# A change to a kernel

A Trainium2 kernel in Tile for eight cores. Each change is traced through the code before it is run; then its result is given, and at the end why.

## The inputs

From the reference program:

~~~python
kernel_name = 'mk_conv_attn_hybrid_d2_conv_nchw512_r2_86bd14'
~~~

The reference program's inputs, by name, type and shape, before any split over the cores:

~~~text
x: bfloat16 [4, 256, 32, 32]
L0_conv_norm_gamma: bfloat16 [256]
L0_conv_norm_beta: bfloat16 [256]
L0_conv_wq: bfloat16 [256, 256]
L0_conv_bq: bfloat16 [256]
L0_conv_wk: bfloat16 [256, 256]
L0_conv_bk: bfloat16 [256]
L0_conv_wv: bfloat16 [256, 256]
L0_conv_bv: bfloat16 [256]
L0_conv_wp: bfloat16 [256, 256]
L0_conv_bp: bfloat16 [256]
L1_attn_q_w: bfloat16 [256, 256]
L1_attn_k_w: bfloat16 [256, 256]
L1_attn_v_w: bfloat16 [256, 256]
L1_attn_o_w: bfloat16 [256, 256]
L1_attn_gate_w: bfloat16 [512, 256]
L1_attn_up_w: bfloat16 [512, 256]
L1_attn_down_w: bfloat16 [256, 512]
L1_attn_norm1_w: bfloat16 [256]
L1_attn_norm2_w: bfloat16 [256]
L1_ffn_gate_w: bfloat16 [8, 256]
L1_ffn_w1: bfloat16 [8, 1024, 256]
L1_ffn_b1: bfloat16 [8, 1024]
L1_ffn_w2: bfloat16 [8, 256, 1024]
L1_ffn_b2: bfloat16 [8, 256]
~~~

## The kernel

This version passes the check below. Parts that the changes do not touch are left out, as marked.

~~~python
import numpy as np
import concourse.bass as bass
import concourse.tile as tile
from concourse import mybir
from concourse.libnrt import (
    TRN2_NUM_CORES_PER_NODE as NODE,
    PhysicalAddress,
    get_dma_mask_from_physical,
    logical_to_physical_core_id,
)
F32 = mybir.dt.float32
F16 = mybir.dt.float16
BF16 = mybir.dt.bfloat16
I32 = mybir.dt.int32
NTL = 15
NOV = NTL - 8
U32 = mybir.dt.uint32
ALU = mybir.AluOpType
ACTF = mybir.ActivationFunctionType
AX = mybir.AxisListType
P = 128
MX = 1.0 - 1e-5
EPS32 = 1.1920928955078125e-07
QK_MAX = 1.05
EK_MIN = 0.8
def input_shard_spec():
    return {
        "x": (("core_a", "core_b"), None, None, None),
        "L1_attn_q_w": (("core_a", "core_b", "hbm"), None),
# ... lines 30 to 38 left out
def kernel(tc, ins, outs):
# ... lines 40 to 42 left out
    from contextlib import ExitStack
    ident_np = np.eye(P, dtype=np.float32)
    grp_np = np.zeros((P, P), np.float32)
    for i in range(P):
        grp_np[i, (i // 8) * 8:(i // 8) * 8 + 8] = 1.0 / 8
    vis_np = np.zeros((2, P, 4), np.float32)
    for c in range(2):
        for s in range(4):
            vis_np[c, :, s] = (c + s) & 1
    ident_d = nc.inline_tensor(ident_np, name="ident_d")
    grp_d = nc.inline_tensor(grp_np, name="grp_d")
    vis_d = nc.inline_tensor(vis_np, name="vis_d")
    with ExitStack() as st:
        sb = st.enter_context(tc.sbuf_pool(name="sb", bufs=1))
        psctx = ExitStack()
        ps = psctx.enter_context(tc.psum_pool(name="ps", bufs=1))
        sactx = ExitStack()
        pool = {"cur": sactx.enter_context(tc.sbuf_pool(name="sbA", bufs=1))}
        KEEP = {"vis", "ident_f", "ident", "identb", "ones", "one8", "tri", "iota8", "iotaj", "iotas", "iotan", "dl", "thr", "tokid",
                "mhalf", "xm", "i8f", "wk_", "r4", "r4i", "b1T", "w_b2", "wmgT", "t1", "mv1", "every"}
        def T(shape, dt=F32, name=None, tag=None, bufs=None):
            kw = {}
            if bufs is not None:
                kw["bufs"] = bufs
            return (sb if name in KEEP else pool["cur"]).tile(shape, dt, name=name, tag=tag or name, **kw)
        def PA(shape, dt=F32, name="pa"):
            return ps.tile(shape, dt, name=name, tag="pa", bufs=2)
        def PB(shape, dt=F32, name="pb"):
            return ps.tile(shape, dt, name=name, tag="pb", bufs=2)
        def PW(shape, dt=F32, name="pw"):
            return ps.tile(shape, dt, name=name, tag="pw", bufs=2)
        def p2p(arm):
            first = arm.logical - arm.logical % 8
            me = arm.pa.phys
            def send(cl, dst, src, sem, to):
                there = logical_to_physical_core_id(first + to, arm.node_id_4, trn_type="TRN2")
                pa = PhysicalAddress.from_phys(there, node_id=arm.node_id_4)
                mask = get_dma_mask_from_physical(me, there)
                cl.remote_dma(dst, src, remote_sem=sem, pid=pa.pnc, routing_id=pa.rid, dma_engine_mask=mask)
                return bin(mask).count("1")
            return arm.logical % 8, send
        pid = nc.partition_id()
        c_idx = pid % 2
# ... lines 86 to 91 left out
        def load_col(name, eng):
            t = T([P, 2], BF16, "c_" + name)
            with nc.allow_non_contiguous_dma(reason="tiny"):
                eng.dma_start(out=t[:], in_=ins[name].rearrange("(r p) -> p r", p=P), allow_slow_non_contiguous=True)
            return t
        def load_row(name):
            t = T([1, 256], BF16, "r_" + name)
            nc.gpsimd.dma_start(out=t[:], in_=ins[name].rearrange("(a b) -> a b", a=1))
            return t
        def load_w(name, rows, cols, eng, src=None, tag=None):
            t = T([P, rows // P, cols], BF16, "w_" + name, tag=tag)
            s = ins[name] if src is None else src
            eng.dma_start(out=t[:], in_=s.rearrange("(r p) c -> p r c", p=P))
            return t
        grp = T([P, P], F32, "grp")
        nc.scalar.dma_start(out=grp[:], in_=grp_d[:, :])
        ident_f = T([P, P], F32, "ident_f")
        nc.scalar.dma_start(out=ident_f[:], in_=ident_d[:, :])
        gamma = load_col("L0_conv_norm_gamma", nc.scalar)
        beta = load_col("L0_conv_norm_beta", nc.scalar)
# ... lines 112 to 117 left out
        mhalf = T([P, 16], F32, "mhalf")
        nc.gpsimd.memset(mhalf[:], -0.5)
        bp_row = load_row("L0_conv_bp")
        vis = T([P, 4], F32, "vis")
# ... lines 122 to 138 left out
        b2_sb = T([8, 256], BF16, "w_b2")
# ... lines 140 to 170 left out
        for src, dst, eng in ((xsb, xo, nc.gpsimd), (hn, hno, nc.vector)):
# ... lines 172 to 175 left out
        identb = T([P, P], BF16, "identb")
        nc.vector.tensor_copy(identb[:], ident_f[:])
        ident = T([P, P], F16, "ident")
# ... lines 179 to 183 left out
        ones = T([P, P], F16, "ones")
        nc.vector.memset(ones[:], 1.0)
        one8 = T([P, 8], F32, "one8")
        nc.vector.memset(one8[:], 1.0)
        tri = T([P, P], F16, "tri")
# ... lines 189 to 191 left out
        iota8 = T([P, 8], F32, "iota8")
        nc.gpsimd.iota(iota8[:], pattern=[[1, 8]], base=0, channel_multiplier=0, allow_small_or_imprecise_dtypes=True)
        iotaj = T([P, NOV], F32, "iotaj")
        nc.gpsimd.iota(iotaj[:], pattern=[[1, NOV]], base=0, channel_multiplier=0, allow_small_or_imprecise_dtypes=True)
        iotan = T([P, P], F16, "iotan")
        nc.gpsimd.iota(iotan[:], pattern=[[1, P]], base=-1024, channel_multiplier=0, allow_small_or_imprecise_dtypes=True)
        iotas = T([P, NOV * P], F16, "iotas")
        nc.gpsimd.iota(iotas[:], pattern=[[1, NOV * P]], base=0, channel_multiplier=0, allow_small_or_imprecise_dtypes=True)
        thr = T([P, 4], F32, "thr")
        nc.gpsimd.iota(thr[:], pattern=[[P, 4]], base=0, channel_multiplier=0, allow_small_or_imprecise_dtypes=True)
        tokid = T([P, 4], F32, "tokid")
        nc.gpsimd.iota(tokid[:], pattern=[[P, 4]], base=0, channel_multiplier=1, allow_small_or_imprecise_dtypes=True)
        evac_flip = [0]
        evac_last = [None]
        def evac(dst, src):
            evac_flip[0] ^= 1
            if evac_flip[0]:
                evac_last[0] = nc.vector.tensor_copy(dst, src)
            else:
                evac_last[0] = nc.scalar.copy(dst, src)
        def transpose_w(src, R, C, dst, alloc=None):
            per = max(1, 8 // R)
            for c0 in range(0, C, per):
                n = min(per, C - c0)
                pt = (alloc or PW)([P, n, R * P], BF16, "ptw")
                for i in range(n):
                    for r in range(R):
                        nc.tensor.transpose(pt[:, i, r * P:(r + 1) * P], src[:, r, (c0 + i) * P:(c0 + i + 1) * P], identb[:])
                evac(dst[:, c0:c0 + n], pt[:])
        wpT = T([P, 2, 256], F16, "wpT")
        transpose_w(wp0, 2, 2, wpT, PB)
        WT = T([P, 2, 256], F16, "WT")
# ... lines 224 to 228 left out
        AT = T([P, 2, 256], F16, "AT")
# ... lines 230 to 255 left out
        wall = T([P, 8, 640], F16, "wall")
        with tc.collective(replica_groups=groups, shared_outs=[wall[:]], sems=1, stream="ws") as cc_:
            (recv,) = cc_.sems
            cc_.remote_dma_broadcast_einops(wall[:], wown[:], remote_sem=recv, repeat="R p f -> S p R f")
            cc_.wait_inc(recv, 16, acquire=[wall[:]])
        wat = [wall[:, :, d * P:(d + 1) * P].rearrange("p r (w c) -> p w r c", w=4) for d in range(2)]
        wgu = T([P, 2, 2, 512], F16, "wgu")
# ... lines 263 to 295 left out
        def conv_score(s):
            pS = conv_ps[s] = PA([P, 1024])
            for hf in range(2):
                for ck in range(2):
                    nc.tensor.matmul(pS[:, hf * 512:(hf + 1) * 512], qp[:, ck, s * P:(s + 1) * P], hn[:, ck, hf * 512:(hf + 1) * 512], start=(ck == 0), stop=(ck == 1))
        def conv_softmax(s):
            pS = conv_ps.pop(s)
            nm = T([P, 1], F32, "nm", bufs=2)
            nc.vector.tensor_reduce(nm[:], pS[:], AX.X, ALU.max, negate=True)
            pe_ = T([P, 1024], F16, "pexp", bufs=3)
            den = T([P, 1], F32, "den", bufs=4)
            nc.scalar.activation(pe_[:], pS[:], ACTF.Exp, bias=nm[:], accum_out=den[:])
            conv_sm[s] = pe_, den
        def conv_tr(s):
            pe_ = conv_sm[s][0]
            pT = PB([P, 8, P], F16, "pT")
            for j in range(8):
                nc.tensor.transpose(pT[:, j], pe_[:, j * P:(j + 1) * P], ident[:])
            pTs = T([P, 8, P], F16, "pTs", bufs=2)
            nc.vector.tensor_copy(pTs[:], pT[:])
            conv_tr_[s] = pTs
# ... lines 317 to 382 left out
        wmgT = T([P, 2, 8], F16, "wmgT")
# ... lines 384 to 436 left out
        KV = 1024 + 4 * 264
# ... lines 438 to 476 left out
        tc.add_manual_dep(op.ins, vlast.ins.name, mybir.DependencyInfo(mybir.DependencyClass.Sync, mybir.DependencyReason.DATA))
        tc.add_manual_dep(op.ins, klast.ins.name, mybir.DependencyInfo(mybir.DependencyClass.Sync, mybir.DependencyReason.DATA))
# ... lines 479 to 484 left out
        psctx = ExitStack()
        ps = psctx.enter_context(tc.psum_pool(name="psB", bufs=1, reuse_waits="tile"))
        def PC(shape, dt=F32, name="pc"):
            return ps.tile(shape, dt, name=name, tag="pc", bufs=4)
        ln = T([P, 4, 256], F32, "ln", tag="g7")
        for s in range(4):
            op = nc.vector.tensor_scalar(ln[:, s], t0[:, s], mvt[:, s, 0:1], rr[:, 0, s:s + 1], ALU.subtract, ALU.mult)
            tc.add_manual_dep(op.ins, vlast.ins.name, mybir.DependencyInfo(mybir.DependencyClass.NoSync, mybir.DependencyReason.DATA))
# ... lines 493 to 499 left out
        h2T = T([P, 2, 512], F16, "h2T", tag="chan", bufs=2)
        x1 = T([P, 4, 256], F32, "x1", tag="g1")
        y1 = T([P, 4, 256], F32, "y1", tag="g3")
# ... lines 503 to 506 left out
        def oproj_slot(s):
            bank = PC([P, 512], F32, "ob")
            p1 = bank[:, 0:128].bitcast(F16)
            po = bank[:, 128:384]
            p2 = bank[:, 384:512].bitcast(F16)
            for d in range(2):
                nc.tensor.transpose(p1[:, d * P:(d + 1) * P], att[:, s, d * P:(d + 1) * P], ident[:])
            nc.vector.tensor_copy(aT[:, :, s * P:(s + 1) * P], p1.rearrange("p (d t) -> p d t", d=2))
            for d in range(2):
                nc.tensor.matmul(po, aT[:, d, s * P:(s + 1) * P], wat[d][:, 3], start=(d == 0), stop=(d == 1), skip_group_check=True)
            nc.vector.tensor_add(x1[:, s], po, ln[:, s])
            jk = T([P, 512], F32, "junk", bufs=3)
            nc.scalar.activation(jk[:, :256], x1[:, s], ACTF.Square, accum_out=ss2[:, s:s + 1])
            nc.vector.tensor_scalar(r3[:, s:s + 1], ss2[:, s:s + 1], 1.0 / 256, EPS32, ALU.mult, ALU.add)
            nc.scalar.activation(r3[:, s:s + 1], r3[:, s:s + 1], ACTF.Ln)
            r3_exp.append(nc.scalar.activation(r3[:, s:s + 1], r3[:, s:s + 1], ACTF.Exp, scale=-0.5))
            nc.vector.scalar_tensor_tensor(h2[:, s], x1[:, s], r3[:, s:s + 1], w2b[:], ALU.mult, ALU.mult)
            nc.gpsimd.tensor_add(y1[:, s], x1[:, s], t0[:, s])
            for d in range(2):
                nc.tensor.transpose(p2[:, d * P:(d + 1) * P], h2[:, s, d * P:(d + 1) * P], ident[:])
            nc.vector.tensor_copy(h2T[:, :, s * P:(s + 1) * P], p2.rearrange("p (d t) -> p d t", d=2))
        def exact_attention():
            kvs2 = (kv_own, kv_oth)
            hmask = T([P, 4], F32, "hmask")
            nc.vector.memset(hmask[:], 0.0)
            for hh in range(4):
                nc.vector.memset(hmask[32 * hh:32 * hh + 32, hh:hh + 1], 1.0)
            lim = T([P, 2, 4], F32, "lim")
            nc.vector.tensor_copy(lim[:, 0], tokid[:])
            nc.vector.scalar_tensor_tensor(lim[:, 1], vis[:], float(P), thr[:], ALU.mult, ALU.add)
            nc.vector.tensor_scalar(lim[:, 1], lim[:, 1], -0.5, None, ALU.add)
            with tc.For_i(0, 2) as d:
                kd = T([P, 2, 512], F16, "kd", tag="hno")
                ksq = T([P, 2, 512], F32, "ksq", tag="vraw")
                vd = T([P, 2, 4, P], F16, "vd", tag="qp")
                for a, t in enumerate(kvs2):
                    nc.vector.tensor_copy(kd[:, a], t[:, bass.ds(d * 512, 512)])
                    v4 = t[:, 1024:].rearrange("p (s h d) -> p s h d", s=4, h=8)[:, :, bass.ds(d * 4, 4)]
                    rek = T([P, 4, 4], F32, "rek", bufs=2)
                    nc.vector.reciprocal(rek[:], v4[:, :, :, 32])
                    nc.vector.tensor_mul(vd[:, a].rearrange("p s (h d) -> p s h d", h=4), v4[:, :, :, 0:32], rek[:].unsqueeze(3).to_broadcast([P, 4, 4, 32]))
                nc.vector.tensor_mul(ksq[:], kd[:], kd[:])
                with tc.For_i(0, 4) as s:
                    qc = T([P, P], F16, "qc", tag="halfq")
                    nc.vector.tensor_copy(qc[:], qT[:].rearrange("p d t -> p (d t)")[:, bass.ds(d * 512 + s * P, P)])
                    msk = T([P, 2, 512], F32, "msk", tag="w_L1_ffn_w2")
                    for a in range(2):
                        nc.vector.tensor_scalar(msk[:, a], iotas[:, 0:512], lim[:, a, bass.ds(s, 1)], -1e30, ALU.is_gt, ALU.mult)
                    with tc.For_i(0, 4) as hh:
                        qh = T([P, P], F16, "qh")
                        nc.vector.tensor_scalar(qh[:], qc[:], hmask[:, bass.ds(hh, 1)], None, ALU.mult)
                        half = T([P, P], F32, "halfneg")
                        nc.vector.tensor_scalar(half[:], hmask[:, bass.ds(hh, 1)].to_broadcast([P, P]), -0.5, None, ALU.mult)
                        vh = T([P, 2, 4, 32], F16, "vh")
                        for a in range(2):
                            nc.vector.tensor_copy(vh[:, a], vd[:, a, :, bass.ds(hh * 32, 32)])
                        pS = PA([P, 2, 512])
                        for a in range(2):
                            nc.tensor.matmul(pS[:, a], qh[:], kd[:, a], start=True, stop=False, skip_group_check=True)
                            nc.tensor.matmul(pS[:, a], half[:], ksq[:, a], start=False, stop=True, skip_group_check=True)
                        Sx = T([P, 2, 512], F32, "Sx", tag="qkraw")
                        nc.vector.tensor_add(Sx[:], pS[:], msk[:])
                        nmx = T([P, 1], F32, "nmx", bufs=2)
                        nc.vector.tensor_reduce(nmx[:], Sx[:], AX.XY, ALU.max, negate=True)
                        nc.vector.tensor_scalar(nmx[:], nmx[:], esc, None, ALU.mult)
                        ex = T([P, 2, 512], F16, "ex", tag="pexp", bufs=3)
                        dn = T([P, 1], F32, "dn", bufs=2)
                        nc.scalar.activation(ex[:], Sx[:], ACTF.Exp, scale=esc, bias=nmx[:], accum_out=dn[:])
                        pT = PC([P, 2, 4, P], F16, "pTx")
                        for a in range(2):
                            for sk in range(4):
                                nc.tensor.transpose(pT[:, a, sk], ex[:, a, sk * P:(sk + 1) * P], ident[:])
                        eT = T([P, 2, 4, P], F16, "eT", tag="pTs", bufs=2)
                        nc.vector.tensor_copy(eT[:], pT[:])
                        po = PC([P, 32], F32, "pox")
                        for a in range(2):
                            for sk in range(4):
                                nc.tensor.matmul(po[:], eT[:, a, sk], vh[:, a, sk], start=(a == 0 and sk == 0), stop=(a == 1 and sk == 3))
                        nc.vector.reciprocal(dn[:], dn[:])
                        nc.vector.tensor_scalar(att[:].rearrange("p a b -> p (a b)")[:, bass.ds(s * 256 + d * P + hh * 32, 32)], po[:], dn[:], None, ALU.mult)
        units = []
        for srci in range(2):
            for sk in range(4):
                for hl in ((0, 1), (2, 3), (4, 5), (6, 7)) if sk < 2 else ((0, 4, 1, 5), (2, 6, 3, 7)):
                    units.append((srci, sk, hl))
        kvs = (kv_own, kv_oth)
        scores = {}
        def score(u):
# ... lines 595 to 597 left out
            kT = kvs[srci][:, 0:1024].rearrange("p (d t) -> p d t", d=2)
            pS = PA([P, nh, 1024 // nh])
            half = nh // 2
            for i in range(half):
                for k in (i, i + half):
                    hd = hl[k]
                    d, hh = hd // 4, hd % 4
                    nc.tensor.matmul(pS[:, k, 0:n], kT[32 * hh:32 * hh + 32, d, sk * P:(sk + 1) * P], qT[32 * hh:32 * hh + 32, d, sk * P:512], start=True, stop=True, skip_group_check=True)
            scores[u] = pS
        safe = T([P, 40], F16, "safe")
        qk2 = T([P, 4, 2], F32, "qk2")
        op = nc.gpsimd.tensor_mul(qk2[:], g[:], g[:])
        tc.add_manual_dep(op.ins, vlast_pool.ins.name, mybir.DependencyInfo(mybir.DependencyClass.NoSync, mybir.DependencyReason.DATA))
        nc.gpsimd.tensor_mul(qk2[:], qk2[:], ss[:])
        nc.gpsimd.tensor_scalar(safe[:, 0:8], qk2[:].rearrange("p a b -> p (a b)"), QK_MAX, None, ALU.is_le)
        nc.gpsimd.tensor_scalar(safe[:, 8:40], kv_oth[:, 1024:].rearrange("p (s d) -> p s d", d=33)[:, :, 32], EK_MIN, None, ALU.is_ge)
        nsafe = T([P, 1], F32, "nsafe")
        unsafe = T([P, 1], I32, "unsafe")
        score(0)
        score(1)
        for u, (srci, sk, hl) in enumerate(units):
            n = (4 - sk) * P
            nh = len(hl)
            vv = kvs[srci][:, 1024:].rearrange("p (s h d) -> p s h d", s=4, h=8)
            pS = scores.pop(u)
            pe2 = T([P, nh, 1024 // nh], F16, "pe2", bufs=4)
            nc.scalar.activation(pe2[:, :, 0:n], pS[:, :, 0:n], ACTF.Exp, scale=esc)
            if u + 2 < len(units):
                score(u + 2)
            if srci == 0:
                nc.vector.tensor_mul(pe2[:, :, 0:P], pe2[:, :, 0:P], trim[:].unsqueeze(1).to_broadcast([P, nh, P]))
            else:
                nc.vector.tensor_scalar(pe2[:, :, 0:P], pe2[:, :, 0:P], vis[:, sk:sk + 1], None, ALU.mult)
            for s in list(range(sk + 1, 4)) + [sk]:
                for i, hd in enumerate(hl):
                    last = srci == 1 and sk == s and hd == 7
                    nc.tensor.matmul(acc[s][:, hd], pe2[:, i, (s - sk) * P:(s - sk + 1) * P], vv[:, sk, hd], start=first[s], stop=last, skip_group_check=True)
                    first[s] = False
            if srci == 1 and hl[-1] == 7:
                if sk == 0:
                    nc.tensor.matmul(accs[0][:, 264:304], ones[:], safe[:], start=False, stop=True, skip_group_check=True)
                    nc.vector.tensor_reduce(nsafe[:], accs[0][:, 264:304], AX.X, ALU.add)
                    nc.vector.tensor_scalar(unsafe[:], nsafe[:], 40.0 * P - 0.5, None, ALU.is_lt)
                nc.vector.reciprocal(rd[:, sk], acc[sk][:, :, 32])
                nc.vector.tensor_mul(att[:, sk].rearrange("p (h d) -> p h d", h=8), acc[sk][:, :, 0:32], rd[:, sk].unsqueeze(2).to_broadcast([P, 8, 32]))
                oproj_slot(sk)
        viol = nc.values_load(unsafe[0:1, 0:1], engines=[mybir.EngineType.PE, mybir.EngineType.Activation, mybir.EngineType.DVE, mybir.EngineType.Pool, mybir.EngineType.SP], min_val=0, max_val=1)
        with tc.If(viol > 0, preferred_fallthrough_block=False, name="rowmax"):
            exact_attention()
            for s in range(4):
                oproj_slot(s)
        pre = nc.scalar.preload_act_table_set("silu_and_others")
        tc.add_manual_dep(pre.ins, r3_exp[-1].ins.name, mybir.DependencyInfo(mybir.DependencyClass.NoSync, mybir.DependencyReason.DATA))
        act = T([P, 4, 512], F16, "act", tag="g2")
        for f in range(4):
            pgu = PA([P, 2, 512])
            for i in range(2):
                for d in range(2):
                    nc.tensor.matmul(pgu[:, i], wgu[:, i, d, f * P:(f + 1) * P], h2T[:, d], start=(d == 0), stop=(d == 1))
            sg = T([P, 512], F32, "sg", tag="junk", bufs=3)
            silu = nc.scalar.activation(sg[:], pgu[:, 0], ACTF.Silu)
            nc.vector.tensor_mul(act[:, f], sg[:], pgu[:, 1])
        pre = nc.scalar.preload_act_table_set("natural_log_exp_and_others")
        tc.add_manual_dep(pre.ins, silu.ins.name, mybir.DependencyInfo(mybir.DependencyClass.NoSync, mybir.DependencyReason.DATA))
        t1 = T([P, 4, 256], F32, "t1")
        mv1 = T([P, 4, 2], F32, "mv1")
        r4 = T([P, 4], F32, "r4")
        r4i = T([P, 4], F32, "r4i")
        nmr4 = T([P, 4], F32, "nmr4")
        xm = T([P, 4, 256], F16, "xm")
        for s in range(4):
            pd = PC([P, 256])
            for f in range(4):
                nc.tensor.matmul(pd[:], act[:, f, s * P:(s + 1) * P], wall[:, :, 512 + 32 * f:544 + 32 * f], start=(f == 0), stop=(f == 3))
            nc.vector.tensor_add(t1[:, s], pd[:], y1[:, s])
            st6 = T([P, 6], F32, "st6", bufs=2)
            nc.vector.bn_stats(st6[:], t1[:, s])
            nc.vector.bn_aggr(mv1[:, s], st6[:])
            nc.vector.tensor_scalar(r4i[:, s:s + 1], mv1[:, s, 1:2], 1e-5, None, ALU.add)
            nc.scalar.activation(r4[:, s:s + 1], r4i[:, s:s + 1], ACTF.Ln)
            nc.scalar.activation(r4[:, s:s + 1], r4[:, s:s + 1], ACTF.Exp, scale=-0.5)
            nc.vector.scalar_tensor_tensor(nmr4[:, s:s + 1], mv1[:, s, 0:1], -1.0, r4[:, s:s + 1], ALU.mult, ALU.mult)
            nc.scalar.activation(xm[:, s], t1[:, s], ACTF.Identity, bias=nmr4[:, s:s + 1], scale=r4[:, s:s + 1])
        def to_chan(src, name):
            dst = T([P, 2, 512], F16, name, tag="chan", bufs=2)
            for d in range(2):
                pt = PC([P, 512], F16, "ptc")
                for s in range(4):
                    nc.tensor.transpose(pt[:, s * P:(s + 1) * P], src[:, s, d * P:(d + 1) * P], ident[:])
                evac(dst[:, d], pt[:])
            return dst
        xmT = to_chan(xm, "xmT")
        lg = T([P, 4, 8], F32, "lg")
        plg = PC([P, 4, 8])
        for s in range(4):
            for d in range(2):
                nc.tensor.matmul(plg[:, s], xmT[:, d, s * P:(s + 1) * P], wmgT[:, d], start=(d == 0), stop=(d == 1))
        nc.vector.tensor_copy(lg[:], plg[:])
        m8 = T([P, 4, 8], F32, "m8")
        i8 = T([P, 4, 8], U32, "i8")
        for s in range(4):
            nc.vector.max(m8[:, s], lg[:, s])
            nc.vector.max_index(i8[:, s], m8[:, s], lg[:, s])
        i8f = T([P, 4, 2], F32, "i8f")
        nc.vector.tensor_copy(i8f[:], i8[:, :, 0:2])
        dl = T([P, 4], F32, "dl")
        psctx.close()
        ps = st.enter_context(tc.psum_pool(name="ps2", bufs=1, reuse_waits="tile"))
        sactx.close()
        pool["cur"] = st.enter_context(tc.sbuf_pool(name="sbM", bufs=1, reuse_waits="tile"))
        o_nat = T([P, 8, 2, 512], BF16, "o_nat")
        nc.gpsimd.memset(o_nat[:].rearrange("p a b c -> p (a b c)").bitcast(F32), 0.0)
        def PB(shape, dt=F32, name="pb"):
            return ps.tile(shape, dt, name=name, tag="pb", bufs=3)
        oh = T([P, 4, 2, 8], F32, "oh")
        sel = T([P, 4, 8], F16, "sel")
        nc.vector.tensor_tensor(oh[:], iota8[:].unsqueeze(1).unsqueeze(1).to_broadcast([P, 4, 2, 8]), i8f[:].unsqueeze(3).to_broadcast([P, 4, 2, 8]), ALU.is_equal)
        nc.vector.tensor_add(sel[:], oh[:, :, 0], oh[:, :, 1])
        prk = PB([P, 5, 8])
        for t in range(4):
            nc.tensor.matmul(prk[:, t], tri[:], sel[:, t], start=True, stop=(t == 0), skip_group_check=True)
            for t2 in range(t):
                nc.tensor.matmul(prk[:, t], ones[:], sel[:, t2], start=False, stop=(t2 == t - 1), skip_group_check=True)
        for t in range(4):
            nc.tensor.matmul(prk[:, 4], ones[:], sel[:, t], start=(t == 0), stop=(t == 3), skip_group_check=True)
        nc.vector.tensor_sub(dl[:], m8[:, :, 0], m8[:, :, 1])
        eop = nc.scalar.activation(dl[:], dl[:], ACTF.Exp, scale=-1.0)
        pre = nc.scalar.preload_act_table_set("gelu_and_others")
        tc.add_manual_dep(pre.ins, eop.ins.name, mybir.DependencyInfo(mybir.DependencyClass.NoSync, mybir.DependencyReason.DATA))
        wk_ = T([P, 4, 2], F32, "wk_")
        dp = T([P, 4], F32, "dp")
        rkS = T([P, 4, 8], F32, "rkS")
        nc.vector.scalar_tensor_tensor(rkS[:], sel[:], -1024.0, prk[:, 0:4], ALU.mult, ALU.add)
        S = T([P, 4, NTL * P], F16, "S")
        CH = [(0, P), (P, P), (2 * P, 2 * P), (4 * P, 4 * P), (8 * P, 4 * P), (12 * P, 3 * P)]
        def build_S(ci, ts=range(4)):
            c0, n = CH[ci]
            for t in ts:
                if c0 < 8 * P:
                    for e in range(c0 // P, (c0 + n) // P):
                        nc.vector.tensor_scalar(S[:, t, e * P:(e + 1) * P], iotan[:], rkS[:, t, e:e + 1], None, ALU.is_equal)
                    continue
                o0 = c0 - 8 * P
                sb_ = T([P, 512], F16, "Sb", bufs=2)
                nc.vector.tensor_scalar(sb_[:, :n], iotas[:, o0:o0 + n], pos[:, t, 1:2], None, ALU.is_equal)
                nc.vector.tensor_scalar(S[:, t, c0:c0 + n], iotas[:, o0:o0 + n], pos[:, t, 0:1], None, ALU.is_equal)
                nc.vector.tensor_add(S[:, t, c0:c0 + n], S[:, t, c0:c0 + n], sb_[:, :n])
        build_S(0)
        R9 = T([P, 4, 9], F16, "R9")
        nc.vector.tensor_copy(R9[:, :, 0:1], tokid[:].unsqueeze(2))
        nc.vector.tensor_scalar(dp[:], dl[:], 1.0, None, ALU.add)
        nc.vector.reciprocal(wk_[:, :, 0], dp[:])
        nc.vector.tensor_mul(wk_[:, :, 1], dl[:], wk_[:, :, 0])
        tmpc = T([P, 4, 2, 8], F32, "tmpc")
        comb = T([P, 4, 8], F32, "comb")
        nc.vector.tensor_mul(tmpc[:], oh[:], wk_[:].unsqueeze(3).to_broadcast([P, 4, 2, 8]))
        nc.vector.tensor_add(comb[:], tmpc[:, :, 0], tmpc[:, :, 1])
        nc.vector.tensor_copy(R9[:, :, 1:9], comb[:])
        pos = T([P, 4, 2], F32, "pos")
        ohj = T([P, NOV, 8], F32, "ohj")
        eji = T([P, NOV], I32, "eji")
        ntot = T([P, 1], I32, "ntot")
        cnt = T([P, 5, 8], F32, "cnt")
        nc.vector.tensor_copy(cnt[:], prk[:])
        def overflow():
            cg = T([P, 8, 3], F32, "cg")
            nc.vector.tensor_tensor(cg[:], cnt[:, 4].unsqueeze(2).to_broadcast([P, 8, 3]), thr[:, 1:4].unsqueeze(1).to_broadcast([P, 8, 3]), ALU.is_gt)
            nt = T([P, 8], F32, "nt")
            nc.vector.tensor_reduce(nt[:], cg[:], AX.X, ALU.add)
            end = T([P, 8], F32, "end")
            nc.vector.tensor_tensor_scan(end[:], one8[:], nt[:], 0.0, ALU.mult, ALU.add)
            nc.vector.tensor_copy(ntot[:], end[:, 7:8])
            ij = iotaj[:].unsqueeze(2).to_broadcast([P, NOV, 8])
            le2 = T([P, NOV, 8], F32, "le2")
            nc.vector.tensor_tensor(le2[:], ij, end[:].unsqueeze(1).to_broadcast([P, NOV, 8]), ALU.is_ge)
            ej = T([P, NOV], F32, "ej")
            nc.vector.tensor_reduce(ej[:], le2[:], AX.X, ALU.add)
            nc.vector.tensor_scalar(eji[:], ej[:], 7.0, None, ALU.min)
            base = T([P, 8], F32, "base")
            nc.vector.tensor_sub(base[:], end[:], nt[:])
            none = T([P, 4, 8], F32, "none")
            nc.vector.tensor_scalar(none[:], cnt[:, 0:4], float(P) - 0.5, -4096.0, ALU.is_lt, ALU.mult)
            nc.vector.tensor_add(none[:], none[:], cnt[:, 0:4])
            z = T([P, 4, 8], F32, "z")
            nc.vector.tensor_scalar(base[:], base[:], -1.0, None, ALU.add)
            nc.vector.scalar_tensor_tensor(z[:], base[:].unsqueeze(1).to_broadcast([P, 4, 8]), float(P), none[:], ALU.mult, ALU.add)
            ohz = T([P, 4, 2, 8], F32, "ohz")
            nc.vector.tensor_mul(ohz[:], oh[:], z[:].unsqueeze(2).to_broadcast([P, 4, 2, 8]))
            nc.vector.tensor_reduce(pos[:], ohz[:], AX.X, ALU.add)
            nc.vector.tensor_scalar(base[:], base[:], 1.0, None, ALU.add)
            nc.vector.tensor_tensor(ohj[:], ij, base[:].unsqueeze(1).to_broadcast([P, NOV, 8]), ALU.is_ge)
            nc.vector.tensor_sub(ohj[:], ohj[:], le2[:])
        t1h = T([P, 4, 256], F16, "t1h", tag="tok16", bufs=2)
        nc.scalar.copy(t1h[:], t1[:])
        combT = T([8, 4, P], F16, "combT")
        pct = ps.tile([8, 4, P], F32, name="pct", tag="pb", bufs=3)
        for s in range(4):
            nc.tensor.transpose(pct[:, s], comb[:, s], ident_f[:])
        nc.scalar.copy(combT[:], pct[:])
        oacc = [ps.tile([P, 512], F32, name="oacc%d" % d, tag="oacc%d" % d, bufs=1) for d in range(2)]
        for d in range(2):
            nc.tensor.matmul(oacc[d][:], b2_sb[:, d * P:(d + 1) * P], combT[:].rearrange("p s t -> p (s t)"), start=True, stop=False, skip_group_check=True)
            for s in range(4):
                nc.tensor.matmul(oacc[d][:, s * P:(s + 1) * P], t1h[:, s, d * P:(d + 1) * P], ident[:], start=False, stop=False, skip_group_check=True)
        b1g = T([P, NOV, 8], F32, "b1g")
        def build_b1(j):
            evp = nc.gpsimd.value_load(eji[0:1, j:j + 1], min_val=0, max_val=7)
            nc.gpsimd.tensor_copy(b1g[:, j], b1T[:, bass.ds(evp * 8, 8)])
        C = T([P, NTL, 512], F16, "C", tag="g6c")
        xs = {}
        def gather(ci):
            c0, n = CH[ci]
            px = [PB([P, 512], F32, "pxs") for _ in range(2)]
            xt = T([P, 2, 512], F16, "xst", bufs=3)
            for d in range(2):
                for t in range(4):
                    nc.tensor.matmul(px[d][:, :n], xm[:, t, d * P:(d + 1) * P], S[:, t, c0:c0 + n], start=(t == 0), stop=(t == 3))
                if ci == 0:
                    evac(xt[:, d, :n], px[d][:, :n])
                else:
                    nc.vector.tensor_copy(xt[:, d, :n], px[d][:, :n])
            nt_ = n // P
            pg = PB([P, 4, 9], F32, "pG")
            for i in range(nt_):
                for t in range(4):
                    nc.tensor.matmul(pg[:, i], S[:, t, c0 + i * P:c0 + (i + 1) * P], R9[:, t], start=(t == 0), stop=(t == 3), skip_group_check=True)
            j0 = c0 // P
            for i in range(nt_):
                xs[j0 + i] = (xt, i)
            return pg, nt_, j0
        def slots(pg, nt_, j0):
            G = T([P, 4, 9], F32, "G", bufs=2)
            nc.vector.tensor_copy(G[:, :nt_], pg[:, :nt_])
            if j0 >= 8:
                gm = T([P, 4, 8], F32, "gm", bufs=2)
                nc.vector.tensor_mul(gm[:, :nt_], G[:, :nt_, 1:9], ohj[:, j0 - 8:j0 - 8 + nt_])
                ws = T([P, 4], F32, "ws", bufs=2)
                nc.vector.tensor_reduce(ws[:, :nt_], gm[:, :nt_], AX.X, ALU.add)
            for i in range(nt_):
                wcol = ws[:, i:i + 1] if j0 >= 8 else G[:, i, 1 + j0 + i:2 + j0 + i]
                nc.vector.tensor_scalar(C[:, j0 + i], iotas[:, 0:512], G[:, i, 0:1], wcol, ALU.is_equal, ALU.mult)
        def weights(j, ev, c0, n):
            if j < 8:
                return every[:, j, c0:c0 + n]
            return every[:, bass.ds(ev, 1), c0:c0 + n].rearrange("p a b -> p (a b)")
        def layer1(j):
            xt, i = xs[j]
            ev = nc.tensor.value_load(eji[0:1, j - 8:j - 7], min_val=0, max_val=7) if j >= 8 else None
            ga_ = T([P, 8, P], F16, "gact", bufs=3)
            for q in range(2):
                ph = ps.tile([P, 4, P], F32, name="ph", tag="ph", bufs=3)
                for k in range(4):
                    ht = q * 4 + k
                    for d in range(2):
                        nc.tensor.matmul(ph[:, k], weights(j, ev, d * 1024 + ht * P, P), xt[:, d, i * P:(i + 1) * P], start=(d == 0), stop=(d == 1), skip_group_check=True)
                for k in range(4):
                    ht = q * 4 + k
                    bias = b1T[:, j * 8 + ht:j * 8 + ht + 1] if j < 8 else b1g[:, j - 8, ht:ht + 1]
                    nc.scalar.activation(ga_[:, ht], ph[:, k], ACTF.Gelu, bias=bias)
            return ga_, ev
        def layer2(j, ga_, ev):
            py = ps.tile([P, 256], F32, name="py", tag="pb", bufs=3)
            for ht in range(8):
                nc.tensor.matmul(py[:], ga_[:, ht], weights(j, ev, 2048 + ht * 256, 256), start=(ht == 0), stop=(ht == 7))
            y = T([P, 256], F16, "y", bufs=2)
            nc.vector.tensor_copy(y[:], py[:])
            return y
        def combine(j, y):
            for d in range(2):
                nc.tensor.matmul(oacc[d][:], y[:, d * P:(d + 1) * P], C[:, j], start=False, stop=True, skip_group_check=True)
        NST = 12
        g0 = gather(0)
        build_S(1)
        pend = None
        for j in range(NST):
            cur = layer1(j)
            if j == 0:
                g1 = gather(1)
                slots(*g0)
                build_S(2)
                overflow()
                nreg = nc.values_load(ntot[0:1, 0:1], engines=[mybir.EngineType.PE, mybir.EngineType.Activation, mybir.EngineType.DVE], min_val=0, max_val=NOV)
                for k in range(NOV):
                    build_b1(k)
            if j == 1:
                g2 = gather(2)
                slots(*g1)
                build_S(3)
            if j == 2:
                slots(*g2)
                g3 = gather(3)
                slots(*g3)
                build_S(4)
            if j == 6:
                slots(*gather(4))
            if pend is not None:
                yy = layer2(j - 1, *pend)
                combine(j - 1, yy)
            pend = cur
        yy = layer2(NST - 1, *pend)
        combine(NST - 1, yy)
        def tail(j):
            if j == NTL:
                return
            with tc.If(nreg > j - 8, preferred_fallthrough_block=(j > NST), name="t%d" % j):
                if j == 12:
                    build_S(5)
                    slots(*gather(5))
                cur = layer1(j)
                yy = layer2(j, *cur)
                combine(j, yy)
                tail(j + 1)
        tail(NST)
        oT = T([P, 2, 512], BF16, "oT")
        for d in range(2):
            evac(oT[:, d], oacc[d][:])
        with tc.collective(replica_groups=groups, shared_outs=[o_nat[:]], sems=8, stream="out") as cl:
            for arm in tc.SwitchCoreId([mybir.EngineType.Pool], n=4 * NODE):
                rank, send = p2p(arm)
                send(cl, o_nat[:, rank].rearrange("p a b -> p (a b)"), oT[:].rearrange("p a b -> p (a b)"), cl.sems[rank], 0)
# ... lines 918 to 923 left out
        for R in range(8):
            b, c = R // 2, R % 2
            for cc in range(2):
                src = o_nat[:, R, cc].rearrange("p (k r t) -> p k r t", k=2, r=2)
                dst = o_seq[:, b, cc].rearrange("p (k u) t -> p k u t", k=2)
                dst = dst[:, :, 1:3] if c else dst[:, :, 0:4:3]
                if cc == 0 or c:
                    nc.vector.tensor_copy(dst, src)
                else:
                    nc.scalar.copy(dst, src)
            if c:
                ov = out[b].rearrange("(cc p) h w -> p cc (h w)", p=P)
                (nc.scalar if b % 2 else nc.sync).dma_start(out=ov, in_=o_seq[:, b].rearrange("p cc a t -> p cc (a t)"))
~~~

## The check

Each version is built for the chip and then run in the instruction-level simulator with its race detector on. The run must end, and the outputs must be finite and agree with the reference within bounds. A version can fail by a data race, a semaphore race, a deadlock, NaN or inf, wrong values, a read of memory that it has not written, or a refusal by the build. The simulator fills memory that was never written with NaN and refuses most reads of bytes that still belong to an earlier tile. Tile gives a tile its slot at its first write; tiles of one tag take their slots in the order in which the code first writes them, while other ready work may be reordered; a deadlock over slots is found when the kernel is built. The race detector takes semaphore waits and drains, with what follows from them, as order. Queue order serves between TensorE's matmuls and transposes, except in the row-tile case below; on another engine it does not order a compute instruction's write after an earlier compute instruction's read, whatever the distance. It also counts as data races, when nothing orders them, two engines on one PSUM bank and 32-partition quadrant, reads included; two matmuls from different row tiles of one tiling mode into one bank and quadrant; and two Pool instructions in which different Q7 cores both read or both write the same 16 partitions, the cores being counted from each operand's start partition. A wait on an engine's compute instruction covers its earlier compute instructions. Most reads of SBUF or PSUM bytes last written under another tensor's name are refused, padding included.

## Change 1, to the kernel above

~~~diff
--- before.py
+++ after.py
@@ -58,7 +58,7 @@
         ps = psctx.enter_context(tc.psum_pool(name="ps", bufs=1))
         sactx = ExitStack()
         pool = {"cur": sactx.enter_context(tc.sbuf_pool(name="sbA", bufs=1))}
-        KEEP = {"vis", "ident_f", "ident", "identb", "ones", "one8", "tri", "iota8", "iotaj", "iotas", "iotan", "dl", "thr", "tokid",
+        KEEP = {"vis", "ident_f", "ident", "identb", "ones", "one8", "tri", "iota8", "iotaj", "iotas", "iotan", "dl", "m8", "t1h", "thr", "tokid",
                 "mhalf", "xm", "i8f", "wk_", "r4", "r4i", "b1T", "w_b2", "wmgT", "t1", "mv1", "every"}
         def T(shape, dt=F32, name=None, tag=None, bufs=None):
             kw = {}
@@ -560,12 +560,13 @@
                         vh = T([P, 2, 4, 32], F16, "vh")
                         for a in range(2):
                             nc.vector.tensor_copy(vh[:, a], vd[:, a, :, bass.ds(hh * 32, 32)])
-                        pS = PA([P, 2, 512])
+                        pS = [PC([P, 512], F32, "pSx") for _ in range(2)]
                         for a in range(2):
-                            nc.tensor.matmul(pS[:, a], qh[:], kd[:, a], start=True, stop=False, skip_group_check=True)
-                            nc.tensor.matmul(pS[:, a], half[:], ksq[:, a], start=False, stop=True, skip_group_check=True)
+                            nc.tensor.matmul(pS[a][:], qh[:], kd[:, a], start=True, stop=False, skip_group_check=True)
+                            nc.tensor.matmul(pS[a][:], half[:], ksq[:, a], start=False, stop=True, skip_group_check=True)
                         Sx = T([P, 2, 512], F32, "Sx", tag="qkraw")
-                        nc.vector.tensor_add(Sx[:], pS[:], msk[:])
+                        for a in range(2):
+                            nc.vector.tensor_add(Sx[:, a], pS[a][:], msk[:, a])
                         nmx = T([P, 1], F32, "nmx", bufs=2)
                         nc.vector.tensor_reduce(nmx[:], Sx[:], AX.XY, ALU.max, negate=True)
                         nc.vector.tensor_scalar(nmx[:], nmx[:], esc, None, ALU.mult)
@@ -641,22 +642,34 @@
                 nc.vector.reciprocal(rd[:, sk], acc[sk][:, :, 32])
                 nc.vector.tensor_mul(att[:, sk].rearrange("p (h d) -> p h d", h=8), acc[sk][:, :, 0:32], rd[:, sk].unsqueeze(2).to_broadcast([P, 8, 32]))
                 oproj_slot(sk)
+        gus = {}
+        def gate_up(hf, f):
+            for i in range(2):
+                for d in range(2):
+                    nc.tensor.matmul(gus[hf, f][:, i], wgu[:, i, d, f * P:(f + 1) * P], h2T[:, d, hf * 256:(hf + 1) * 256], start=(d == 0), stop=(d == 1), skip_group_check=True)
+        for f in range(0, 4, 2):
+            two = PA([P, 2, 2, 256], F32, "gu0")
+            gus[0, f], gus[0, f + 1] = two[:, 0], two[:, 1]
+            gate_up(0, f)
+            gate_up(0, f + 1)
         viol = nc.values_load(unsafe[0:1, 0:1], engines=[mybir.EngineType.PE, mybir.EngineType.Activation, mybir.EngineType.DVE, mybir.EngineType.Pool, mybir.EngineType.SP], min_val=0, max_val=1)
         with tc.If(viol > 0, preferred_fallthrough_block=False, name="rowmax"):
             exact_attention()
             for s in range(4):
                 oproj_slot(s)
+            for f in range(4):
+                gate_up(0, f)
         pre = nc.scalar.preload_act_table_set("silu_and_others")
         tc.add_manual_dep(pre.ins, r3_exp[-1].ins.name, mybir.DependencyInfo(mybir.DependencyClass.NoSync, mybir.DependencyReason.DATA))
         act = T([P, 4, 512], F16, "act", tag="g2")
         for f in range(4):
-            pgu = PA([P, 2, 512])
-            for i in range(2):
-                for d in range(2):
-                    nc.tensor.matmul(pgu[:, i], wgu[:, i, d, f * P:(f + 1) * P], h2T[:, d], start=(d == 0), stop=(d == 1))
-            sg = T([P, 512], F32, "sg", tag="junk", bufs=3)
-            silu = nc.scalar.activation(sg[:], pgu[:, 0], ACTF.Silu)
-            nc.vector.tensor_mul(act[:, f], sg[:], pgu[:, 1])
+            gus[1, f] = PC([P, 2, 256], F32, "gu1")
+            gate_up(1, f)
+        for hf in range(2):
+            for f in range(4):
+                sg = T([P, 256], F32, "sg", tag="junkq", bufs=2)
+                silu = nc.scalar.activation(sg[:], gus[hf, f][:, 0], ACTF.Silu)
+                nc.vector.tensor_mul(act[:, f, hf * 256:(hf + 1) * 256], sg[:], gus[hf, f][:, 1])
         pre = nc.scalar.preload_act_table_set("natural_log_exp_and_others")
         tc.add_manual_dep(pre.ins, silu.ins.name, mybir.DependencyInfo(mybir.DependencyClass.NoSync, mybir.DependencyReason.DATA))
         t1 = T([P, 4, 256], F32, "t1")
@@ -665,37 +678,40 @@
         r4i = T([P, 4], F32, "r4i")
         nmr4 = T([P, 4], F32, "nmr4")
         xm = T([P, 4, 256], F16, "xm")
+        t1h = T([P, 4, 256], F16, "t1h")
+        lg = T([P, 4, 8], F32, "lg")
+        m8 = T([P, 4, 8], F32, "m8")
+        i8 = T([P, 4, 8], U32, "i8")
+        xmT = T([P, 2, 512], F16, "xmT", tag="chan", bufs=2)
+        pds = []
+        for k in range(2):
+            two = PA([P, 2, 512], F32, "pd")
+            pds += [two[:, 0, 0:256], two[:, 1, 0:256]]
         for s in range(4):
-            pd = PC([P, 256])
             for f in range(4):
-                nc.tensor.matmul(pd[:], act[:, f, s * P:(s + 1) * P], wall[:, :, 512 + 32 * f:544 + 32 * f], start=(f == 0), stop=(f == 3))
-            nc.vector.tensor_add(t1[:, s], pd[:], y1[:, s])
+                nc.tensor.matmul(pds[s], act[:, f, s * P:(s + 1) * P], wall[:, :, 512 + 32 * f:544 + 32 * f], start=(f == 0), stop=(f == 3))
+            nc.vector.tensor_add(t1[:, s], pds[s], y1[:, s])
             st6 = T([P, 6], F32, "st6", bufs=2)
             nc.vector.bn_stats(st6[:], t1[:, s])
             nc.vector.bn_aggr(mv1[:, s], st6[:])
             nc.vector.tensor_scalar(r4i[:, s:s + 1], mv1[:, s, 1:2], 1e-5, None, ALU.add)
             nc.scalar.activation(r4[:, s:s + 1], r4i[:, s:s + 1], ACTF.Ln)
             nc.scalar.activation(r4[:, s:s + 1], r4[:, s:s + 1], ACTF.Exp, scale=-0.5)
-            nc.vector.scalar_tensor_tensor(nmr4[:, s:s + 1], mv1[:, s, 0:1], -1.0, r4[:, s:s + 1], ALU.mult, ALU.mult)
-            nc.scalar.activation(xm[:, s], t1[:, s], ACTF.Identity, bias=nmr4[:, s:s + 1], scale=r4[:, s:s + 1])
-        def to_chan(src, name):
-            dst = T([P, 2, 512], F16, name, tag="chan", bufs=2)
-            for d in range(2):
-                pt = PC([P, 512], F16, "ptc")
-                for s in range(4):
-                    nc.tensor.transpose(pt[:, s * P:(s + 1) * P], src[:, s, d * P:(d + 1) * P], ident[:])
-                evac(dst[:, d], pt[:])
-            return dst
-        xmT = to_chan(xm, "xmT")
-        lg = T([P, 4, 8], F32, "lg")
-        plg = PC([P, 4, 8])
-        for s in range(4):
-            for d in range(2):
-                nc.tensor.matmul(plg[:, s], xmT[:, d, s * P:(s + 1) * P], wmgT[:, d], start=(d == 0), stop=(d == 1))
-        nc.vector.tensor_copy(lg[:], plg[:])
-        m8 = T([P, 4, 8], F32, "m8")
-        i8 = T([P, 4, 8], U32, "i8")
-        for s in range(4):
+            if s % 2:
+                nc.vector.tensor_scalar(xm[:, s], t1[:, s], mv1[:, s, 0:1], r4[:, s:s + 1], ALU.subtract, ALU.mult)
+            else:
+                nc.vector.scalar_tensor_tensor(nmr4[:, s:s + 1], mv1[:, s, 0:1], -1.0, r4[:, s:s + 1], ALU.mult, ALU.mult)
+                nc.scalar.activation(xm[:, s], t1[:, s], ACTF.Identity, bias=nmr4[:, s:s + 1], scale=r4[:, s:s + 1])
+            nc.gpsimd.tensor_copy(t1h[:, s], t1[:, s])
+            bank = PC([P, 512], F32, "ptl")
+            pt = bank[:, 0:P].bitcast(F16).rearrange("p (d t) -> p d t", d=2)
+            plg = bank[:, P:P + 8]
+            for d in range(2):
+                nc.tensor.transpose(pt[:, d], xm[:, s, d * P:(d + 1) * P], ident[:])
+            evac(xmT[:, :, s * P:(s + 1) * P], pt)
+            for d in range(2):
+                nc.tensor.matmul(plg, xmT[:, d, s * P:(s + 1) * P], wmgT[:, d], start=(d == 0), stop=(d == 1), skip_group_check=True)
+            nc.vector.tensor_copy(lg[:, s], plg)
             nc.vector.max(m8[:, s], lg[:, s])
             nc.vector.max_index(i8[:, s], m8[:, s], lg[:, s])
         i8f = T([P, 4, 2], F32, "i8f")
@@ -787,18 +803,18 @@
             nc.vector.tensor_scalar(base[:], base[:], 1.0, None, ALU.add)
             nc.vector.tensor_tensor(ohj[:], ij, base[:].unsqueeze(1).to_broadcast([P, NOV, 8]), ALU.is_ge)
             nc.vector.tensor_sub(ohj[:], ohj[:], le2[:])
-        t1h = T([P, 4, 256], F16, "t1h", tag="tok16", bufs=2)
-        nc.scalar.copy(t1h[:], t1[:])
-        combT = T([8, 4, P], F16, "combT")
-        pct = ps.tile([8, 4, P], F32, name="pct", tag="pb", bufs=3)
-        for s in range(4):
-            nc.tensor.transpose(pct[:, s], comb[:, s], ident_f[:])
-        nc.scalar.copy(combT[:], pct[:])
         oacc = [ps.tile([P, 512], F32, name="oacc%d" % d, tag="oacc%d" % d, bufs=1) for d in range(2)]
         for d in range(2):
-            nc.tensor.matmul(oacc[d][:], b2_sb[:, d * P:(d + 1) * P], combT[:].rearrange("p s t -> p (s t)"), start=True, stop=False, skip_group_check=True)
             for s in range(4):
-                nc.tensor.matmul(oacc[d][:, s * P:(s + 1) * P], t1h[:, s, d * P:(d + 1) * P], ident[:], start=False, stop=False, skip_group_check=True)
+                nc.tensor.matmul(oacc[d][:, s * P:(s + 1) * P], t1h[:, s, d * P:(d + 1) * P], ident[:], start=(s == 0), stop=False, skip_group_check=True)
+        def bias2():
+            combT = T([8, 4, P], F16, "combT")
+            pct = ps.tile([8, 4, P], F32, name="pct", tag="pb", bufs=3)
+            for s in range(4):
+                nc.tensor.transpose(pct[:, s], comb[:, s], ident_f[:])
+            nc.vector.tensor_copy(combT[:], pct[:])
+            for d in range(2):
+                nc.tensor.matmul(oacc[d][:], b2_sb[:, d * P:(d + 1) * P], combT[:].rearrange("p s t -> p (s t)"), start=False, stop=False, skip_group_check=True)
         b1g = T([P, NOV, 8], F32, "b1g")
         def build_b1(j):
             evp = nc.gpsimd.value_load(eji[0:1, j:j + 1], min_val=0, max_val=7)
@@ -876,7 +892,6 @@
                 slots(*g0)
                 build_S(2)
                 overflow()
-                nreg = nc.values_load(ntot[0:1, 0:1], engines=[mybir.EngineType.PE, mybir.EngineType.Activation, mybir.EngineType.DVE], min_val=0, max_val=NOV)
                 for k in range(NOV):
                     build_b1(k)
             if j == 1:
@@ -888,8 +903,11 @@
                 g3 = gather(3)
                 slots(*g3)
                 build_S(4)
+                bias2()
             if j == 6:
                 slots(*gather(4))
+            if j == 9:
+                nreg = nc.values_load(ntot[0:1, 0:1], engines=[mybir.EngineType.PE, mybir.EngineType.Activation, mybir.EngineType.DVE], min_val=0, max_val=NOV)
             if pend is not None:
                 yy = layer2(j - 1, *pend)
                 combine(j - 1, yy)
~~~

### Trace

1. The hunks, in order.
- KEEP gains "m8" and "t1h", so both go to pool `sb`.
- `exact_attention`: `pS` becomes two one-bank tiles of tag "pc" (4 slots), and the add is split by `a`.
- Gate/up: `gu0` is two tiles of tag "pa", written before the `If` and rewritten in it; `gu1` is four "pc" tiles after it. `sg` becomes [P,256] under tag "junkq", 2 buffers.
- Down projection: `pds` is two "pa" tiles, one bank per slot. Per-slot transposes and router matmuls share a "pc" bank `ptl`. Odd `xm` moves to DVE, `t1h` to Pool.
- `oacc` is started by the `t1h` matmul of s=0; the bias moves to `bias2()` at j==2, and `combT` is copied on DVE.
- `nreg` is loaded at j==9.

2. KEEP and space. `m8` is read by `tensor_sub(dl[:], m8...)` after `sactx.close()`, and `t1h` by the `oacc` matmuls. Both now lie in `sb`, open to the end. In the first phase `t1h` adds 2 KiB; `m8` only changes pool. The second phase loses the two 2 KiB "tok16" buffers. Too many allocations are left out to form the total.

3. `exact_attention`. Does an iteration need more "pc" slots than exist? It takes pSx, pSx, pTx, pox: four tiles of 2 KiB, four slots. Both pSx are released after the two `tensor_add` calls, before pTx is needed. Each `pS[a]` has its own start/stop pair in its own bank. `Sx[:, a]`, `pS[a][:]` and `msk[:, a]` are all [P,512], with one PSUM input on DVE.

4. `gu0` slots. PA holds two slots of two banks. The last score tiles are read by `activation(pe2...)` of the last units and then released, so the two `gu0` tiles can be placed. Inside the `If` nothing takes "pa" any longer, because pSx moved to "pc". No slot cycle appears there.

5. `gu0` values. `two[:, 0]` is [P,2,256] F32, 2048 bytes, exactly one bank. For i=0, d=0 starts and d=1 adds. Then i=1, d=0 starts and clears the bits of the whole bank. Does that spoil i=0? The Trainium skill's PSUM page says a start clears bits and not data; group i=0 is finished, so its sums stay.

6. `gate_up(0, f)` reads `h2T[:, d, 0:256]`, written by `oproj_slot(0)` and `(1)`. If the branch is taken, `oproj_slot` rewrites `h2T` and the four `gate_up(0, f)` calls start the same banks again. The old matmuls' reads against the new DVE writes are tracked by access history. Both paths leave complete data.

7. `gu1` takes all four "pc" slots after the `ob` tiles are evacuated; it reads columns 256:512. Silu order is (0,0)..(0,3),(1,0)..(1,3). `sg` has two buffers; the third silu waits for the first mul. The mul needs `sg`, so ACT and DVE reads of a given bank are ordered. `act` gets columns 0:256 for hf 0 and 256:512 for hf 1, all four `f` each.

8. `pds`. The first tile waits for gu0 f=0,1 to be read, the second for f=2,3; neither of those reads depends on `pds`. Slot s=0 uses bank 0 of tile 0, s=1 bank 1, so the matmul for s=1 does not touch the bank the `t1` add for s=0 reads. `act[:, f, s*P...]` is complete for s=0,1 after hf 0, for s=2,3 after hf 1.

9. `xm`. For s=1,3: `(t1 - mean) * r4`, with two fp32 pointer scalars. For s=0,2: `r4*t1 - mean*r4`. The values agree. `nmr4` columns 1 and 3 are never written; is any read? The only reader is in the even branch.

10. `ptl` bank. `pt` is F32 columns 0:128 seen as 256 F16, [P,2,128]; `plg` is columns 128:136. The F16 transposes write even, aligned runs. Could PE write `plg` while `evac` reads `pt` in the same bank and quadrants? The `plg` matmul takes `xmT[:, d, s*P...]` as operand, which `evac` writes, so it waits for that read. `lg[:, s]` is copied after d=1. Start on d=0 clears only bits; `pt` needs none. Four `ptl` tiles follow four `gu1` tiles in "pc", each free after its mul.

11. `i8f` reads `i8` after all four slots wrote it. `t1h[:, s]` is a Pool SBUF-to-SBUF cast of `t1[:, s]`; every such copy starts at partition 0, so the Q7 split is the same throughout. Its DVE producer and PE reader are cross-engine pairs that get semaphores.

12. `oacc` start. s=0 with start=True clears the whole bank and writes columns 0:128; s=1..3 with start=False find clear bits and overwrite. After them all 512 columns have bits set in all quadrants. What if s=1 were issued before s=0, the columns being disjoint? Dependencies inside a PSUM tensor are kept by bank, two TensorE instructions getting queue order; matmuls complete in program order. So s=0 stays first.

13. `bias2` at j==2. combine(0) was traced at j==1; bias2 adds over all 512 columns with start=False, then combine(1) at the end of trip j=2. Addition order does not matter. `comb` and `b2_sb` are written long before; `comb` has its own tag. Its K=8 matmul and the K=128 ones use different tiling modes, and the rows start at 0 in both, so this is not the pair of different row tiles in one mode.

14. "pb" slots (3). prk, px, px, pG0; prk is freed by the `cnt` copy, traced before. j=0: px, px, pG1, then slots(g0) frees pG0. j=1: px, px, pG2, with pG1 still held: px takes the third slot, and each evacuation frees the next. At worst pG1 and pG2 are held, then slots(g1). py follows. j=2: slots(g2), px, px, pG3, slots(g3), pct, py. pct is freed by the DVE copy, which waits only on its transposes. No cycle is formed.

15. `nreg` at j==9 precedes `tail(NST)`, its only reader; `ntot` is written in `overflow()` at j==0 and has no sharer. The DVE, PE and ACT loads wait on that write.

16. Weighing. No certain fault was met. The riskiest new access is the router matmul into the `ptl` bank beside `evac`'s read, closed by `xmT` being its operand; next is the `oacc` start by s=0, closed by bank-level order in TensorE's queue. What remains open is the unformed SBUF total. The forecast is that this version passes.

Verdict before the run: it passes the check (chance of passing: 82 in 100).

### Result

The version passed the check.

## Why change 1 passed

A near version deadlocked:

~~~text
concourse.bass_interp.DeadlockException: Deadlock detected!
Tile pa_1768 (needed by I-1708, BassTileLoopBlock from kernel.py::538) is waiting for a slot of tag 'pa' (without tag= or offset=, a tile's tag is its name) of pool 'psB' (bufs=2); all of that tag's slots are held by gu0_1665, gu0_1674.
If the tiles on a line above must be live at the same time, raise bufs= for their tag or give some of them another tag.
Core 0, ins I-1804, InstMatmult from kernel.py::513 deadlocked waiting for instruction I-1802, InstTensorScalarPtr from kernel.py::586 to complete in instruction I-1804
[cut]
~~~

From that version to this one:

~~~diff
--- before.py
+++ after.py
@@ -59,5 +59,5 @@
         sactx = ExitStack()
         pool = {"cur": sactx.enter_context(tc.sbuf_pool(name="sbA", bufs=1))}
-        KEEP = {"vis", "ident_f", "ident", "identb", "ones", "one8", "tri", "iota8", "iotaj", "iotas", "iotan", "dl", "t1h", "thr", "tokid",
+        KEEP = {"vis", "ident_f", "ident", "identb", "ones", "one8", "tri", "iota8", "iotaj", "iotas", "iotan", "dl", "m8", "t1h", "thr", "tokid",
                 "mhalf", "xm", "i8f", "wk_", "r4", "r4i", "b1T", "w_b2", "wmgT", "t1", "mv1", "every"}
         def T(shape, dt=F32, name=None, tag=None, bufs=None):
@@ -561,10 +561,11 @@
                         for a in range(2):
                             nc.vector.tensor_copy(vh[:, a], vd[:, a, :, bass.ds(hh * 32, 32)])
-                        pS = PA([P, 2, 512])
+                        pS = [PC([P, 512], F32, "pSx") for _ in range(2)]
                         for a in range(2):
-                            nc.tensor.matmul(pS[:, a], qh[:], kd[:, a], start=True, stop=False, skip_group_check=True)
-                            nc.tensor.matmul(pS[:, a], half[:], ksq[:, a], start=False, stop=True, skip_group_check=True)
+                            nc.tensor.matmul(pS[a][:], qh[:], kd[:, a], start=True, stop=False, skip_group_check=True)
+                            nc.tensor.matmul(pS[a][:], half[:], ksq[:, a], start=False, stop=True, skip_group_check=True)
                         Sx = T([P, 2, 512], F32, "Sx", tag="qkraw")
-                        nc.vector.tensor_add(Sx[:], pS[:], msk[:])
+                        for a in range(2):
+                            nc.vector.tensor_add(Sx[:, a], pS[a][:], msk[:, a])
                         nmx = T([P, 1], F32, "nmx", bufs=2)
                         nc.vector.tensor_reduce(nmx[:], Sx[:], AX.XY, ALU.max, negate=True)
@@ -806,5 +807,5 @@
         for d in range(2):
             for s in range(4):
-                nc.tensor.matmul(oacc[d][:, s * P:(s + 1) * P], t1h[:, s, d * P:(d + 1) * P], ident[:], start=True, stop=False, skip_group_check=True)
+                nc.tensor.matmul(oacc[d][:, s * P:(s + 1) * P], t1h[:, s, d * P:(d + 1) * P], ident[:], start=(s == 0), stop=False, skip_group_check=True)
         def bias2():
             combT = T([8, 4, P], F16, "combT")
~~~

The riskiest place is the tag "pa" across the `If`. Both of its slots are taken by `two = PA([P, 2, 2, 256], F32, "gu0")` before the branch. They stay held until the Silu loop after it, since `gate_up(0, f)` inside the branch and the `gus[hf, f]` reads still use them.

Any "pa" tile first needed inside `exact_attention` would wait for a release that comes only after the branch. The line that keeps this right is `pS = [PC([P, 512], F32, "pSx") for _ in range(2)]`. It moves the score tile to tag "pc", whose four slots hold no tile that must outlive the branch; `gu1` is first written after it.

The near version kept `pS = PA([P, 2, 512])` there. Its message says just that: tile pa_1768, needed by a loop block, waits for a slot of tag 'pa' (bufs=2) of pool 'psB', all held by gu0_1665 and gu0_1674. The rule, that a tile keeps its slot until its last access and that the tag's slots are all there are, comes from the message and the code.

The near version's `start=True` for every `s` of `oacc` and its KEEP without "m8" also differ, but the message says nothing of them.

On a chip. No chip run of this version is shown, and a pass in the simulator leaves that open.

The trace in hindsight. The forecast was right. Steps 3 and 4 decided it: four "pc" tiles in four slots, and "nothing takes "pa" any longer, because pSx moved to "pc"", which is the cause the near run shows.

Step 2 says "Too many allocations are left out to form the total"; the build's success settles that doubt.

Step 12 is sound on values: the start at `s == 0` clears the bank's bits, and later columns overwrite. The Trainium skill's PSUM page supports this.

Step 14 lists the pool's "pb" tiles by trip; counted again, its conclusion stands.

To carry over. When a PSUM tile is written before an `If` and read after it, count its slot as held throughout the branch, and check that the tiles of that tag allocated inside the branch fit in the slots that are left; here none were left.
